# A change to a kernel

A Trainium2 kernel in raw Bass. Each change is traced through the code before it is run; then its result is given, and at the end why.

## The inputs

From the reference program:

~~~python
kernel_name = 'mk_xattn_seq_d4_seqx_r8_95a095'
~~~

The reference program's inputs, by name, type and shape:

~~~text
x: float32 [8, 128, 256]
ctx_2048: float32 [8, 128, 256]
mask_BxS2_bf1: bool [8, 128]
mask_BxS2_ik0: int32 [8, 128]
mask_1x1xSxS2_fc1: float32 [1, 1, 128, 128]
mask_Bx1xSxS2_ff1: float32 [8, 1, 128, 128]
L0_xattn_ln1_w: float32 [256]
L0_xattn_ln1_b: float32 [256]
L0_xattn_q_w: float32 [256, 256]
L0_xattn_q_b: float32 [256]
L0_xattn_k_w: float32 [256, 256]
L0_xattn_k_b: float32 [256]
L0_xattn_v_w: float32 [256, 256]
L0_xattn_v_b: float32 [256]
L0_xattn_cproj_w: float32 [256, 256]
L0_xattn_cproj_b: float32 [256]
L0_xattn_ln2_w: float32 [256]
L0_xattn_ln2_b: float32 [256]
L0_xattn_fc_w: float32 [256, 1024]
L0_xattn_fc_b: float32 [1024]
L0_xattn_proj_w: float32 [1024, 256]
L0_xattn_proj_b: float32 [256]
L1_xattn_q_w: float32 [256, 256]
L1_xattn_q_b: float32 [256]
L1_xattn_kv_w: float32 [256, 512]
L1_xattn_kv_b: float32 [512]
L1_xattn_out_w: float32 [256, 256]
L1_xattn_out_b: float32 [256]
L1_xattn_postnorm_w: float32 [256]
L1_xattn_mlp_w1: float32 [256, 1024]
L1_xattn_mlp_b1: float32 [1024]
L1_xattn_mlp_w2: float32 [1024, 256]
L1_xattn_mlp_b2: float32 [256]
L2_xattn_ln1_scale: float32 [256]
L2_xattn_ln1_offset: float32 [256]
L2_xattn_wq1: float32 [256, 2048]
L2_xattn_bq1: float32 [2048]
L2_xattn_wk1: float32 [256, 2048]
L2_xattn_bk1: float32 [2048]
L2_xattn_wv1: float32 [256, 2048]
L2_xattn_bv1: float32 [2048]
L2_xattn_wo1: float32 [2048, 256]
L2_xattn_bo1: float32 [256]
L2_xattn_bias_k1: float32 [1, 1, 16, 128]
L2_xattn_bias_v1: float32 [1, 1, 16, 128]
L2_xattn_ln2_scale: float32 [256]
L2_xattn_ln2_offset: float32 [256]
L2_xattn_wq2: float32 [256, 2048]
L2_xattn_bq2: float32 [2048]
L2_xattn_wk2: float32 [256, 2048]
L2_xattn_bk2: float32 [2048]
L2_xattn_wv2: float32 [256, 2048]
L2_xattn_bv2: float32 [2048]
L2_xattn_wo2: float32 [2048, 256]
L2_xattn_bo2: float32 [256]
L2_xattn_bias_k2: float32 [1, 1, 16, 128]
L2_xattn_bias_v2: float32 [1, 1, 16, 128]
L2_xattn_ln_mlp_scale: float32 [256]
L2_xattn_ln_mlp_offset: float32 [256]
L2_xattn_w_fc1: float32 [256, 1024]
L2_xattn_b_fc1: float32 [1024]
L2_xattn_w_fc2: float32 [1024, 256]
L2_xattn_b_fc2: float32 [256]
L3_xattn_ln1_s: float32 [256]
L3_xattn_ln1_b: float32 [256]
L3_xattn_w_qkv: float32 [256, 768]
L3_xattn_b_qkv: float32 [768]
L3_xattn_w_ao: float32 [256, 256]
L3_xattn_b_ao: float32 [256]
L3_xattn_ln2_s: float32 [256]
L3_xattn_ln2_b: float32 [256]
L3_xattn_w_q: float32 [256, 256]
L3_xattn_b_q: float32 [256]
L3_xattn_w_kv: float32 [256, 512]
L3_xattn_b_kv: float32 [512]
L3_xattn_w_co: float32 [256, 256]
L3_xattn_b_co: float32 [256]
L3_xattn_ln3_s: float32 [256]
L3_xattn_ln3_b: float32 [256]
L3_xattn_w1: float32 [256, 1024]
L3_xattn_b1: float32 [1024]
L3_xattn_w2: float32 [1024, 256]
L3_xattn_b2: float32 [256]
~~~

## The kernel

This version passes the check below. Parts that the changes do not touch are left out, as marked.

~~~python
import numpy as np
import concourse.bass as bass
from concourse import mybir
from concourse.alu_op_type import AluOpType as ALU
from contextlib import ExitStack, contextmanager
F32 = mybir.dt.float32
F32R = mybir.dt.float32r
ACT = mybir.ActivationFunctionType
AX = mybir.AxisListType
P = 128
B, S, D = 8, 128, 256
H, HD = 16, 16
HK = 128
F = 1024
G = 4
NG = B // G
NS = 2
SB = G // NS
T = SB * S
C = D // P
FC = F // P
HC = P // HD
BANK = 512
BIG = 3.4028234663852886e38
COLS = [("L0_ln1_w", 2), ("L0_ln1_b", 2), ("L0_q_b", 2), ("L0_k_b", 2), ("L0_v_b", 2), ("L0_ln2_w", 2),
# ... lines 26 to 32 left out
NCOL = sum(n for _, n in COLS)
ROWS = ["L0_cproj_b", "L0_proj_b", "L1_out_b", "L1_mlp_b2", "L2_bo1", "L2_bo2", "L2_b_fc2", "L3_b_ao", "L3_b_co",
        "L3_b2"]
WEIGHTS_A = [("L0_q_w", D, D), ("L0_k_w", D, D), ("L0_v_w", D, D), ("L0_cproj_w", D, D), ("L0_fc_w", D, F), ("L0_proj_w", F, D),
             ("L1_q_w", D, D), ("L1_k_w", D, D), ("L1_v_w", D, D), ("L1_out_w", D, D), ("L1_mlp_w1", D, F), ("L1_mlp_w2", F, D)]
WEIGHTS_C = [("L2_w_fc1", D, F), ("L2_w_fc2", F, D), ("L3_w_qkv", D, 3 * D), ("L3_w_ao", D, D), ("L3_w_q", D, D),
             ("L3_w_kv", D, 2 * D), ("L3_w_co", D, D), ("L3_w1", D, F), ("L3_w2", F, D)]
WEIGHT_COLS = sum(k // P * n for _, k, n in WEIGHTS_A)
assert WEIGHT_COLS == sum(k // P * n for _, k, n in WEIGHTS_C)
class Counter:
    def __init__(self, sem, base):
        self.sem, self.base, self.here = sem, base, 0
class Program:
    def __init__(self, nc, ctx, plan):
        self.nc, self.ctx, self.plan, self.found = nc, ctx, plan, {"seed": {}, "events": set()}
        self.engines = {"PE": nc.tensor, "ACT": nc.scalar, "DVE": nc.vector, "POOL": nc.gpsimd, "SP": nc.sync}
        self.counters, self.idle = {}, {}
        self.said = {}
        self.reached = {}
        self.turn, self.step = None, {}
        for name in ["PE", "ACT", "DVE", "POOL"] + list(plan.get("seed", {})):
            self.counter(name)
    def counter(self, name):
        if name not in self.counters:
            sem = self.ctx.enter_context(self.nc.semaphore(f"s_{name}"))
            seed = self.plan.get("seed", {}).get(name, 0)
            if seed:
                self.nc.sync.sem_inc(sem, seed)
            self.counters[name] = Counter(sem, seed)
        return self.counters[name]
    def say(self, name, instr, *events):
        c = self.counter(name)
        by = 1 if name in self.engines else 16
        instr.then_inc(c.sem, by)
        c.here += by
        for event in events:
            self.said[event] = (name, c.here, 0)
            self.found["events"].add(event)
        return instr
    def wait(self, engine, *events):
        most = {}
        for event in events:
            if event not in self.said:
                assert self.turn is None or event not in self.plan.get("events", ()), event
                continue
            name, value, back = self.said[event]
            value -= back * self.step.get(name, 0)
            most[name] = max(most.get(name, value), value)
        for name, value in most.items():
            if self.reached.get((engine, name), value - 1) >= value:
                continue
            self.reached[engine, name] = value
            c = self.counters[name]
            at = c.base + value
            if self.turn is not None and self.step.get(name, 0):
                at = self.turn * self.step[name] + at
            self.engines[engine].wait_ge(c.sem, at)
            if engine == "SP":
                self.wait_ahead(engine)
    def wait_ahead(self, engine):
        if self.turn is None:
            return
        if engine not in self.idle:
            self.idle[engine] = self.ctx.enter_context(self.nc.semaphore(f"idle_{engine}"))
        self.engines[engine].sem_inc(self.idle[engine], 1)
    def everyone(self, but=()):
        for name, c in self.counters.items():
            if name in but or not c.here:
                continue
# ... lines 102 to 104 left out
        keep = {n for n in self.counters if n in but}
        self.said = {e: (n, v + 0, b) for e, (n, v, b) in self.said.items() if n in keep}
        for n, c in self.counters.items():
            if n not in keep:
                c.base, c.here = c.base + c.here, 0
        self.reached = {}
    @contextmanager
    def loop(self, name, turns, but=()):
        self.everyone(but)
        plan = self.plan.get(name, {"step": {}, "said": {}})
        self.step = plan["step"]
        for event, (n, v) in plan["said"].items():
            self.said[event] = (n, v, 1)
        with self.nc.Fori(0, turns) as turn:
            self.turn = turn
            yield turn
        step = {n: c.here for n, c in self.counters.items() if c.here and n not in but}
        assert not self.plan or plan["step"] == step, (name, plan["step"], step)
        self.found[name] = {"step": step, "said": {e: (n, v) for e, (n, v, b) in self.said.items() if not b and n not in but}}
        for n, v in step.items():
            self.found["seed"][n] = max(self.found["seed"].get(n, 0), v)
            self.counters[n].base += (turns - 1) * v
        self.turn, self.step, self.reached = None, {}, {}
        self.said = {e: (n, v, 0) for e, (n, v, b) in self.said.items() if not b}
def staged(n, stages, at=None):
    for t in range(n + max(lag for lag, _ in stages)):
        if at and t in at:
            at[t]()
        for lag, stage in stages:
            if 0 <= t - lag < n:
                stage(t - lag)
def build(nc, ins, out, plan):
    with ExitStack() as ctx:
        p = Program(nc, ctx, plan)
        say, wait = p.say, p.wait
        pe, act, dve, pool, sp = nc.tensor, nc.scalar, nc.vector, nc.gpsimd, nc.sync
        def sb(name, shape, where=ctx, dtype=F32):
            return where.enter_context(nc.sbuf_tensor(name, shape, dtype))
        psum = ctx.enter_context(nc.psum_tensor("psum", [P, 8, BANK], F32))
        def bank(k):
            return psum[:, k, :]
# ... lines 146 to 154 left out
        hT_all = sb("hT_all", [P, C, B * S])
        col, at = {}, 0
        for name, n in COLS:
            col[name] = cols[:, at:at + n]
            at += n
        def row(name):
            return rows[:, ROWS.index(name), :]
        for k in range(2):
            n = min(P, NCOL - k * P)
            say("dma_setup", sp.dma_start(col_rows[0:n, k, :], ins["cols"][k * P:k * P + n, :]), "cols loaded")
        w = {}
        def place_weights(table):
            at = 0
            for name, k, n in table:
                w[name] = weights[:, at:at + k // P * n].rearrange("p (c n) -> p c n", n=n)
                at += k // P * n
        pool.memset(half[:, :], -0.5)
        say("POOL", pool.memset(ident[:, :], 0.0), "ident cleared")
        say("POOL", pool.memset(of_head[:, :], 1.0), "of_head filled")
        wait("POOL", "ident cleared")
        say("POOL", pool.affine_select(out=ident[:, :], in_=ident[:, :], compare_op=ALU.not_equal, fill=1.0,
                                       base=0, pattern=[[-1, P]], channel_multiplier=1), "ident made")
        wait("POOL", "of_head filled")
        say("POOL", pool.affine_select(out=of_head[:, :], in_=of_head[:, :], compare_op=ALU.is_ge, fill=0.0, base=0,
                                       pattern=[[-HD, HC]], channel_multiplier=1), "of_head cut below")
        wait("POOL", "of_head cut below")
        say("POOL", pool.affine_select(out=of_head[:, :], in_=of_head[:, :], compare_op=ALU.is_ge, fill=0.0, base=HD - 1,
                                       pattern=[[HD, HC]], channel_multiplier=-1), "of_head made")
        wait("PE", "ident made")
        wait("PE", "cols loaded")
        for k in range(2):
            n = min(P, NCOL - k * P)
            say("PE", pe.transpose(bank(1)[:, k * P:k * P + n], col_rows[0:n, k, :], ident[0:n, 0:n]), "cols turned")
        wait("DVE", "cols turned")
        say("DVE", dve.tensor_copy(cols[:, :], bank(1)[:, 0:NCOL]), "cols made", "bank 1 drained")
        wait("DVE", "cols made")
        scale16 = float(1.0 / np.sqrt(np.float32(HD)))
        scaleK = float(1.0 / np.sqrt(np.float32(HK)))
        scale_of = {"L0_q_b": scale16, "L1_q_b": 1.0 / HD, "L3_b_q": scale16, "L2_bq1": scaleK, "L2_bq2": scaleK}
        for name, scale in scale_of.items():
            dve.tensor_scalar(col[name], col[name], scale, None, ALU.mult)
        dve.tensor_scalar(col["L3_b_qkv"][:, 0:C], col["L3_b_qkv"][:, 0:C], scale16, None, ALU.mult)
        for j in "12":
            say("DVE", dve.tensor_tensor(col["L2_bk" + j], col["L2_bk" + j], col["L2_bias_k" + j], ALU.subtract), "cols made")
        lin = {"bank": 0, "engine": 0}
        def next_bank(of):
            lin["bank"] += 1
            return of[lin["bank"] % len(of)]
        def next_engine():
            lin["engine"] += 1
            return ("ACT", "DVE")[lin["engine"] % 2]
        ALL = tuple(range(8))
        UPPER = (4, 5, 6, 7)
        LOWER = (0, 1, 2, 3)
        def affine(e, dst, src, scale, bias, *events):
            if e == "ACT":
                i = act.activation(dst, src, ACT.Identity, bias=0.0 if bias is None else bias,
                                   scale=1.0 if scale is None else scale)
            elif bias is None:
                i = dve.tensor_scalar(dst, src, 1.0 if scale is None else scale, None, ALU.mult)
            elif scale is None:
                i = dve.tensor_scalar(dst, src, bias, None, ALU.add)
            else:
                i = dve.tensor_scalar(dst, src, scale, bias, ALU.mult, ALU.add)
            say(e, i, *events)
        def norm(tag, x, batches, xn, st, rms=False):
            eps = 1e-6 if rms else 1e-5
            lo, hi = batches[0], batches[-1] + 1
            mean = st["mv"][:, lo:hi, 0]
            var = st["mv"][:, lo:hi, 1]
            wait("DVE", tag + "x ready")
            for b in batches:
                say("DVE", dve.bn_stats(st["bn"][:, 6 * b:6 * b + 6], x[:, b, :]), tag + "stats")
            wait("DVE", tag + "stats", tag + "ve read")
            p.wait_ahead("DVE")
            for b in batches:
                say("DVE", dve.bn_aggr(st["mv"][:, b, :], st["bn"][:, 6 * b:6 * b + 6]), tag + "moments")
            wait("DVE", tag + "moments")
            if rms:
                say("DVE", dve.tensor_tensor(st["ve"][:, lo:hi], mean, mean, ALU.mult), tag + "mean squared")
                wait("DVE", tag + "mean squared")
                say("DVE", dve.scalar_tensor_tensor(out=st["ve"][:, lo:hi], in0=st["ve"][:, lo:hi], scalar=eps, in1=var,
                                                    op0=ALU.add, op1=ALU.add), tag + "ve")
            else:
                say("DVE", dve.tensor_scalar(st["ve"][:, lo:hi], var, eps, None, ALU.add), tag + "ve")
            wait("POOL", tag + "ve")
            say("POOL", pool.tensor_tensor(st["rstd"][:, lo:hi], st["ve"][:, lo:hi], half[:, 0:hi - lo], ALU.pow),
                tag + "rstd", tag + "ve read")
            wait("DVE", tag + "rstd", tag + "xn turned")
            for b in batches:
                if rms:
                    i = dve.tensor_scalar(xn[:, b, :], x[:, b, :], st["rstd"][:, b:b + 1], None, ALU.mult)
                else:
                    i = dve.tensor_scalar(xn[:, b, :], x[:, b, :], st["mv"][:, b, 0:1], st["rstd"][:, b:b + 1],
                                          ALU.subtract, ALU.mult)
                say("DVE", i, tag + "xn ready", tag + "x normed")
        def to_features(src, ready, turned, dst, dst_ready, dst_free, scale=None, bias=None, banks=ALL, engine=None):
            k = next_bank(banks)
            wait("PE", ready, f"bank {k} drained")
            for c in range(C):
                for b in range(SB):
                    i = pe.transpose(bank(k)[:, (c * SB + b) * P:(c * SB + b + 1) * P], src[:, b, c * P:(c + 1) * P], ident[:, :])
            say("PE", i, f"bank {k} filled", turned)
            e = engine or next_engine()
            wait(e, f"bank {k} filled", *dst_free)
            for c in range(C):
                affine(e, dst[:, c, :], bank(k)[:, c * T:(c + 1) * T], None if scale is None else scale[:, c:c + 1],
                       None if bias is None else bias[:, c:c + 1], dst_ready, f"bank {k} drained")
        def linear_features(wt, src, ready, used, outs, drain, banks=ALL):
            for m in outs[::2]:
                k = next_bank(banks)
                wait("PE", ready, f"bank {k} drained")
                for n in range(2):
                    for c in range(C):
                        i = pe.matmul(bank(k)[:, n * T:(n + 1) * T], wt[:, c, (m + n) * P:(m + n + 1) * P], src[:, c, :],
                                      start=c == 0, stop=c == C - 1)
                say("PE", i, f"bank {k} filled", used)
                drain(m, k)
        def linear_tokens(wt, src, ready, used, banks=ALL):
            k = next_bank(banks)
            wait("PE", ready, f"bank {k} drained")
            for b in range(SB):
                for c in range(C):
                    i = pe.matmul(bank(k)[:, b * D:(b + 1) * D], src[:, c, b * P:(b + 1) * P], wt[:, c, :],
                                  start=c == 0, stop=c == C - 1)
            say("PE", i, f"bank {k} filled", used)
            return k
        class Stream:
            def __init__(self, t, where, n_src):
                def b(name, shape):
                    return sb(t + name, shape, where)
# ... lines 286 to 297 left out
            def fetch(self, turn, k):
                t = self.t
                wait("ACT", t + "x stored", t + "x copied", t + "x normed", t + "x turned", t + "cT used")
                p.wait_ahead("ACT")
                say("ACT", act.copy(self.x[:, :, :], x_all[:, bass.ds(turn * G + k * SB, SB), :]), t + "x ready")
                say("ACT", act.copy(self.cT[:, :, :], ctxT_all[:, :, bass.ds(turn * G * S + k * T, T)]), t + "cT ready")
            def norm(self, x=None, batches=range(SB), rms=False):
                norm(self.t, self.x if x is None else x, list(batches), self.xn, self.st, rms)
            def normed_features(self, scale, bias, banks=ALL):
                t = self.t
                to_features(self.xn, t + "xn ready", t + "xn turned", self.hT, t + "hT ready", [t + "hT used"], scale, bias, banks)
            def residual(self, name):
                t = self.t
                wait("POOL", t + "x ready", t + "xb used", t + "x normed")
                say("POOL", pool.tensor_tensor(self.xb[:, :, :], self.x[:, :, :],
                                               row(name).unsqueeze(1).to_broadcast([P, SB, D]), ALU.add), t + "xb ready", t + "x copied")
            def queries(self, wt, bias, scale, banks=ALL):
                t = self.t
                def drain(m, k):
                    wait("DVE", f"bank {k} filled", t + "qT spread 0", t + "qT spread 1")
                    for n in range(2):
                        affine("DVE", self.qT[:, n, :], bank(k)[:, n * T:(n + 1) * T], scale, bias[:, n:n + 1],
                               t + "qT ready", f"bank {k} drained")
                    self.spread()
                linear_features(wt, self.hT, t + "hT ready", t + "hT used", range(C), drain, banks)
            def spread(self):
                t = self.t
                wait("DVE", t + "qT ready", t + "qm used", t + "aT used")
                for j in range(HC):
                    affine("DVE", self.qm[:, 0, j, :], self.qT[:, 0, :], of_head[:, j:j + 1], None, t + "qm 0 ready", t + "qT spread 0")
                wait("POOL", t + "qT ready", t + "qm used")
                say("POOL", pool.tensor_tensor(self.qm[:, 1, :, :], self.qT[:, 1:2, :].to_broadcast([P, HC, T]),
                                               of_head[:, :].unsqueeze(2).to_broadcast([P, HC, T]), ALU.mult),
                    t + "qm 1 ready", t + "qT spread 1")
            def keys(self, wt, bias, src, ready, used, s, banks=ALL):
                t = self.t
                def drain(m, k):
                    wait("ACT", f"bank {k} filled", t + "kT used")
                    for n in range(2):
                        affine("ACT", self.kT[:, n, s, :], bank(k)[:, n * T:(n + 1) * T], None, bias[:, n:n + 1], t + f"kT {s} ready",
                               f"bank {k} drained")
                linear_features(wt, src, ready, used, range(C), drain, banks)
            def values(self, wt, src, ready, used, s, banks=ALL):
                t = self.t
                k = linear_tokens(wt, src, ready, used, banks)
                wait("ACT", f"bank {k} filled", t + "vaug used")
                affine("ACT", self.vaug[:, s, :, :, 0:HD].rearrange("p b h d -> p (b h) d"),
                       bank(k).rearrange("p (g d) -> p g d", d=HD), None, None, t + "vaug ready", f"bank {k} drained")
            def mlp_up(self, w1, b1, func, outs=range(FC), banks=ALL):
                t = self.t
                def drain(m, k):
                    wait("ACT", f"bank {k} filled", t + "aT used", t + "qm used")
                    for n in range(2):
                        say("ACT", act.activation(self.aT[:, m + n, :], bank(k)[:, n * T:(n + 1) * T], func,
                                                  bias=b1[:, m + n:m + n + 1]), t + "aT ready", f"bank {k} drained")
                linear_features(w1, self.hT, t + "hT ready", t + "hT used", outs, drain, banks)
            def mlp_down(self, w2):
                t = self.t
                k = next_bank(ALL)
                wait("PE", t + "aT ready", f"bank {k} drained")
                for b in range(SB):
                    for c in range(FC):
                        i = pe.matmul(bank(k)[:, b * D:(b + 1) * D], self.aT[:, c, b * P:(b + 1) * P], w2[:, c, :],
                                      start=c == 0, stop=c == FC - 1)
                say("PE", i, f"bank {k} filled", t + "aT used")
                wait("DVE", f"bank {k} filled", t + "xb ready", t + "x copied", t + "x turned", t + "x stored")
                say("DVE", dve.tensor_tensor(self.x[:, :, :], bank(k).rearrange("p (b d) -> p b d", b=SB), self.xb[:, :, :],
                                             ALU.add), t + "x ready", t + "xb used", f"bank {k} drained")
        def attention(streams, sh, n_src, mask_stage, v_bias, w_out, into_xb, after, at):
            per = 8 // n_src
            nk = n_src * S
            n_batch = H // per
            units = [(s, b, k * per // HC, k * per % HC, k % 2) for s in streams for b in range(SB) for k in range(n_batch)]
            def drained(r):
                return f"bank {2 * r} drained", f"bank {2 * r + 1} drained"
            def scores(u):
                s, b, c, h0, r = units[u]
                wait("PE", s.t + f"qm {c} ready", *(s.t + f"kT {n} ready" for n in range(n_src)), *drained(r))
                both = psum[:, 2 * r:2 * r + 2, :].rearrange("p g k -> p (g k)")
                for n in range(per):
                    i = pe.matmul(both[:, n * nk:(n + 1) * nk], s.qm[:, c, h0 + n, b * S:(b + 1) * S],
                                  s.kT[:, c, 0:n_src, b * S:(b + 1) * S], start=True, stop=True)
                say("PE", i, f"banks {r} scored", s.t + "qm used", s.t + "kT used")
# ... lines 381 to 396 left out
            def turn(u):
                v = u % len(sh["tiles"])
                for n in range(2):
                    wait("PE", f"tile {v} exp", f"bank {4 + n} drained")
                    for q in range(4):
                        i = pe.transpose(bank(4 + n)[:, q * P:(q + 1) * P], sh["tiles"][v][:, (4 * n + q) * P:(4 * n + q + 1) * P], ident[:, :])
                    say("PE", i, f"bank {4 + n} filled", f"tile {v} turned")
                    wait("ACT", f"bank {4 + n} filled", f"PT {u % 2} used")
                    say("ACT", act.copy(sh["PT"][:, u % 2, n, :], bank(4 + n)), f"PT {u % 2} {n} ready", f"bank {4 + n} drained")
            def weigh(u):
                s, b, c, h0, _ = units[u]
                if u % n_batch == 0:
                    wait("PE", "bank 6 drained")
                for n in range(per):
                    h = HC * c + h0 + n
                    for src in range(n_src):
                        q = n * n_src + src
                        wait("PE", f"PT {u % 2} {q // 4} ready", s.t + "vaug ready")
                        i = pe.matmul(bank(6)[:, h * 17:(h + 1) * 17], sh["PT"][:, u % 2, q // 4, (q % 4) * P:(q % 4 + 1) * P],
                                      s.vaug[:, src, b, h, :], start=src == 0, stop=src == n_src - 1)
                say("PE", i, "bank 6 filled", f"PT {u % 2} used", s.t + "vaug used")
            def last(stage):
                return lambda u: stage(*units[u][0:2]) if u % n_batch == n_batch - 1 else None
            def divide(s, b):
                t = s.t
                ov = bank(6)[:, 0:H * 17].rearrange("p (h d) -> p h d", d=17)
                wait("DVE", "bank 6 filled", t + "on turned")
                say("DVE", dve.reciprocal(s.rec[:, :].unsqueeze(2), ov[:, :, 16:17]), t + "rec")
                wait("DVE", t + "rec")
                say("DVE", dve.tensor_tensor(s.on[:, :].rearrange("p (h d) -> p h d", d=HD), ov[:, :, 0:HD],
                                             s.rec[:, :].unsqueeze(2).to_broadcast([P, H, HD]), ALU.mult), t + "on ready", "bank 6 drained")
            def features(s, b):
                t = s.t
                wait("PE", t + "on ready", "bank 7 drained")
                for c in range(C):
                    i = pe.transpose(bank(7)[:, c * P:(c + 1) * P], s.on[:, c * P:(c + 1) * P], ident[:, :])
                say("PE", i, "bank 7 filled", t + "on turned")
                wait("DVE", "bank 7 filled", t + f"OT {b} used")
                for c in range(C):
                    affine("DVE", s.OT[:, b, c, :], bank(7)[:, c * P:(c + 1) * P], None, v_bias[:, c:c + 1], t + f"OT {b} ready", "bank 7 drained")
            def project(s, b):
                t = s.t
                wait("PE", t + f"OT {b} ready", "bank 7 drained")
                for c in range(C):
                    i = pe.matmul(bank(7)[:, 0:D], s.OT[:, b, c, :], w_out[:, c, :], start=c == 0, stop=c == C - 1)
                say("PE", i, "bank 7 filled", t + f"OT {b} used")
                wait("DVE", "bank 7 filled", t + "xb ready", *([] if into_xb else [t + "x copied", t + "x turned"]))
                say("DVE", dve.tensor_tensor((s.xb if into_xb else s.x)[:, b, :], bank(7)[:, 0:D], s.xb[:, b, :], ALU.add),
                    t + "x ready", t + "xb used", "bank 7 drained")
                after(s, b)
            staged(len(units), [(2, turn), (0, scores), (0, softmax), (3, weigh), (3, last(divide)), (4, last(features)),
                                (5, last(project))], at)
        def shared_buffers(where, t):
            return {"tiles": [sb(f"{t}tile{k}", [P, 2 * BANK], where) for k in range(3)],
                    "PT": sb(t + "PT", [P, 2, 2, BANK], where), "max": sb(t + "max", [P, 2, 8], where)}
        def block(streams, sh, project_in, n_src, mask_stage, v_bias, w_out, row_out, into_xb, rms, meanwhile, started=False):
            for s in streams[1:] if started else streams:
                s.residual(row_out)
            if not started:
                project_in(streams[0], ALL)
            n_units = NS * SB * 2 * n_src
            at = {2: lambda: project_in(streams[1], UPPER)}
            at.update({n_units + (2 if n_src == 1 else 0) + k: f for k, f in enumerate(meanwhile)})
            attention(streams, sh, n_src, mask_stage, v_bias, w_out, into_xb,
                      lambda s, b: s.norm(s.xb if into_xb else s.x, [b], rms), at)
        class MLP:
            def __init__(self, streams, scale_bias, w1, b1, func, w2, row_out, after=lambda s: None, loaded=()):
                self.streams, self.scale_bias, self.up, self.w2 = streams, scale_bias, (w1, b1, func), w2
                self.row_out, self.after, self.loaded = row_out, after, loaded
            def begin(self, banks=LOWER):
                wait("PE", *self.loaded)
                first = self.streams[0]
                first.residual(self.row_out)
                first.normed_features(*self.scale_bias, banks)
            def meanwhile(self):
                first = self.streams[0]
                return [self.begin] + [lambda outs=outs: first.mlp_up(*self.up, outs, LOWER) for outs in (range(FC // 2), range(FC // 2, FC))]
            def rest(self):
                first, second = self.streams
                second.residual(self.row_out)
                second.normed_features(*self.scale_bias)
                first.mlp_down(self.w2)
                self.after(first)
                second.mlp_up(*self.up)
                second.mlp_down(self.w2)
                self.after(second)
            def all(self):
                self.begin(ALL)
                self.streams[0].mlp_up(*self.up)
                self.rest()
        raw = {f"{n}{k}": sb(f"raw {n}{k}", [P, C, HK]) for n in "qk" for k in range(2)}
        raw["v"], raw["o"] = sb("raw v", [P, C, 2 * HK]), sb("raw o", [P, 2, D])
        def load_qk_weights(j, k, head):
            for n in "qk":
                wait("SP", f"w{n}{k} cut")
                say(f"dma_w{n}{k}", sp.dma_start(raw[f"{n}{k}"][:, :, :], ins[f"w{n}{j}"].rearrange("(c p) n -> p c n", p=P)[:, :, bass.ds(head * HK, HK)]),
                    f"w{n}{k} loaded")
        def load_first(j):
            load_qk_weights(j, 1, 0)
        with ExitStack() as scope:
            streams = [Stream(f"A{k} ", scope, 2) for k in range(NS)]
            sh = shared_buffers(scope, "A ")
            m0 = sb("m0", [P, B, S], scope)
            m1 = sb("m1", [P, B, 2, S], scope)
            m0_raw = sh["tiles"][0][:, 0:B * S // 4].bitcast(mybir.dt.uint8)
            m1_raw = sh["tiles"][1][:, :].bitcast(mybir.dt.int32)
            place_weights(WEIGHTS_A)
            ctx_raw = hT_all[:, :, :].rearrange("p c t -> p (c t)").rearrange("p (b d) -> p b d", b=B)
            say("dma_ctx", sp.dma_start(ctx_raw, ins["ctx"].rearrange("b s d -> s b d")), "ctx loaded")
            say("dma_x", sp.dma_start(x_all[:, :, :], ins["x"].rearrange("b s d -> s b d")), "x loaded")
            late, done = ("L0 attention weights", "L0 MLP weights", "L1 weights"), 0
            for counter, n in zip(late, (4, 6, len(WEIGHTS_A))):
                until = sum(k // P * cols_ for _, k, cols_ in WEIGHTS_A[:n])
                say(counter, sp.dma_start(weights[:, done:until], ins["weights_a"][:, done:until]), counter)
                done = until
                if n == 4:
                    say("dma_setup2", sp.dma_start(m0_raw, ins["mask_bf1"].partition_broadcast(P)), "key masks loaded")
                    say("dma_setup2", sp.dma_start(m1_raw, ins["mask_ik0"].partition_broadcast(P)), "key masks loaded")
                    say("dma_setup2", sp.dma_start(rows[:, :, :].rearrange("p a b -> p (a b)"), ins["rows"].partition_broadcast(P)),
                        "key masks loaded")
            for n in range(B // SB):
                to_features(ctx_raw[:, n * SB:(n + 1) * SB, :], "ctx loaded", "ctx turned", ctxT_all[:, :, n * T:(n + 1) * T], "ctxT ready", [])
            say("POOL", pool.memset(m1[:, :, 1, :], 0.0), "m1 cleared")
            wait("DVE", "key masks loaded")
            dve.tensor_scalar(m0[:, :, :].rearrange("p b s -> p (b s)"), m0_raw, 0.0, -BIG, ALU.is_equal, ALU.mult)
            say("DVE", dve.tensor_scalar(m1[:, :, 0, :], m1_raw.rearrange("p (b s) -> p b s", b=B), 0.0, -BIG, ALU.is_equal,
                                         ALU.mult), "masks made")
            load_first(1)
            with p.loop("A", NG, but=late + ("dma_wq1", "dma_wk1")) as turn:
                for k, s in enumerate(streams):
                    s.fetch(turn, k)
                    s.norm()
                def key_mask(mask, n):
                    def stage(s, b, sc, tv, per, nk, v, drained):
                        i = turn * G + streams.index(s) * SB + b
                        mb = mask[:, bass.ds(i, 1), :].to_broadcast([P, per, nk])
                        say("DVE", dve.tensor_tensor(tv, sc, mb, ALU.add), f"tile {v} masked", *drained)
                    return stage
                def project_in0(s, banks):
                    t = s.t
                    wait("PE", "L0 attention weights")
                    s.normed_features(col["L0_ln1_w"], col["L0_ln1_b"], banks)
                    s.queries(w["L0_q_w"], col["L0_q_b"], scale16, banks)
                    s.keys(w["L0_k_w"], col["L0_k_b"], s.cT, t + "cT ready", t + "cT used", 0, banks)
                    s.values(w["L0_v_w"], s.cT, t + "cT ready", t + "cT used", 0, banks)
                mlp = MLP(streams, (col["L0_ln2_w"], col["L0_ln2_b"]), w["L0_fc_w"], col["L0_fc_b"], ACT.Gelu_apprx_tanh,
                          w["L0_proj_w"], "L0_proj_b", loaded=("L0 MLP weights",))
                block(streams, sh, project_in0, 1, key_mask(m0, 1), col["L0_v_b"], w["L0_cproj_w"], "L0_cproj_b", False, False,
                      mlp.meanwhile())
                mlp.rest()
                def project_in1(s, banks):
                    t = s.t
                    wait("PE", "L1 weights")
                    to_features(s.x, t + "x ready", t + "x turned", s.hT, t + "hT ready", [t + "hT used"], banks=banks)
                    s.queries(w["L1_q_w"], col["L1_q_b"], 1.0 / HD, banks)
                    for n, (src, name) in enumerate(((s.cT, "cT"), (s.hT, "hT"))):
                        s.keys(w["L1_k_w"], col["L1_k_b"], src, f"{t}{name} ready", f"{t}{name} used", n, banks)
                        s.values(w["L1_v_w"], src, f"{t}{name} ready", f"{t}{name} used", n, banks)
                mlp = MLP(streams, (col["L1_postnorm_w"], None), w["L1_mlp_w1"], col["L1_mlp_b1"], ACT.Gelu_apprx_tanh,
                          w["L1_mlp_w2"], "L1_mlp_b2", lambda s: s.norm())
                block(streams, sh, project_in1, 2, key_mask(m1[:, :, :, :].rearrange("p b n s -> p b (n s)"), 2), col["L1_v_b"],
                      w["L1_out_w"], "L1_out_b", True, True, mlp.meanwhile())
                mlp.rest()
                for k, s in enumerate(streams):
                    t = s.t
                    to_features(s.xn, t + "xn ready", t + "xn turned", hT_all[:, :, bass.ds(turn * G * S + k * T, T)], t + "hT_all", [],
                                col["L2_ln1_scale"], col["L2_ln1_offset"], engine="DVE")
                    wait("POOL", t + "x ready")
                    p.wait_ahead("POOL")
                    say("POOL", pool.tensor_tensor(x_all[:, bass.ds(turn * G + k * SB, SB), :], s.x[:, :, :],
                                                   row("L2_bo1").unsqueeze(1).to_broadcast([P, SB, D]), ALU.add), t + "x stored")
        p.everyone()
        place_weights(WEIGHTS_C)
        with ExitStack() as scope:
            NP_ = H // 2
            PIECE = WEIGHT_COLS // (NP_ - 2)
            def b2(name, shape):
                return sb(f"B {name}", shape, scope)
            def parts(name, shape):
                return [sb(f"B {name} {part}", shape, scope, F32R) for part in ("hi", "lo")]
            PASSES = ((0, 0), (0, 1), (1, 0))
            cut = {n: parts(n, [P, 2, t.shape[-1]]) for n, t in raw.items()}
            hT, cT = parts("hT", [P, C, B * S]), parts("cT", [P, C, B * S])
            qT = [b2(f"qT{k}", [P, B * S]) for k in range(2)]
            kT = [b2(f"kT{k}", [P, B * S]) for k in range(2)]
            vv = b2("v", [P, B, 2 * HK])
            tiles = [b2(f"tile{k}", [P, B * S]) for k in range(2)]
            PT = b2("PT", [P, 2, 2, BANK])
            OT = [parts(f"OT{k}", [P, B * S]) for k in range(2)]
            st2 = {n: b2(n, [P, 2, B]) for n in ("max", "own", "sum", "rec")}
            bv = b2("bv", [P, H * HK])
            bcol = b2("bcol", [P, 2, 2])
            bvcol = b2("bvcol", [P, 2])
            norm_st = [{n: b2(n + str(k), shape) for n, shape in (("bn", [P, 6 * SB]), ("mv", [P, SB, 2]), ("ve", [P, SB]), ("rstd", [P, SB]))}
                       for k in range(2)]
            xs, xn = ([t[:, n * SB * D:(n + 1) * SB * D].rearrange("p (b d) -> p b d", b=SB) for t in tiles] for n in range(2))
            def cut_all(src, dst, name):
                for c in range(C):
                    say("ACT", act.copy(dst[0][:, c, :], src[:, c, :]), f"{name} hi")
                    wait("DVE", f"{name} hi")
                    say("DVE", dve.tensor_tensor(dst[1][:, c, :], src[:, c, :], dst[0][:, c, :], ALU.subtract), f"{name} cut")
            def cut_weights(n):
                wait("POOL", f"w{n} loaded", f"{n} projected")
                p.wait_ahead("POOL")
                say("POOL", pool.tensor_copy(cut[n][0][:, :, :], raw[n][:, :, :]), f"w{n} hi")
                wait("POOL", f"w{n} hi")
                say("POOL", pool.tensor_tensor(cut[n][1][:, :, :], raw[n][:, :, :], cut[n][0][:, :, :], ALU.subtract), f"w{n} cut")
            def cross_attention(j):
                def load_qk_biases(k, head):
                    wait("POOL", f"q {k} ready", f"k {k} ready")
                    p.wait_ahead("POOL")
                    pool.tensor_copy(bcol[:, k, 0:1], col[f"L2_bq{j}"][:, bass.ds(head, 1)])
                    say("POOL", pool.tensor_copy(bcol[:, k, 1:2], col[f"L2_bk{j}"][:, bass.ds(head, 1)]), f"bias {k} ready")
                def load_v(turn):
                    wait("SP", "wv cut")
                    say("dma_wv", sp.dma_start(raw["v"][:, :, :], ins[f"wv{j}"].rearrange("(c p) n -> p c n", p=P)[:, :, bass.ds(turn * 2 * HK, 2 * HK)]),
                        "wv loaded")
                def load_o(turn):
                    wait("SP", "wo cut")
                    say("dma_wo", sp.dma_start(raw["o"][:, :, :], ins[f"wo{j}"].rearrange("(h p) n -> p h n", p=P)[:, bass.ds(turn * 2, 2), :]),
                        "wo loaded")
                def load_bias_v(turn):
                    wait("POOL", "OT 0 ready", "OT 1 ready")
                    p.wait_ahead("POOL")
                    say("POOL", pool.tensor_copy(bvcol[:, :], col[f"L2_bias_v{j}"][:, bass.ds(turn * 2, 2)]), "bias_v ready")
# ... lines 622 to 635 left out
                def values(n, turn, b_):
                    wait("PE", "wv cut", f"bank {b_} drained")
                    for k in range(2):
                        for c in range(C):
                            for cp, wp in PASSES:
                                i = pe.matmul(bank(b_)[:, k * 2 * HK:(k + 1) * 2 * HK], cT[cp][:, c, (2 * n + k) * S:(2 * n + k + 1) * S],
                                              cut["v"][wp][:, c, :], start=(c, cp, wp) == (0, 0, 0), stop=c == C - 1 and cp == 1)
                    say("PE", i, f"bank {b_} filled", "v projected")
                    wait("DVE", f"bank {b_} filled", "v 1 weighed")
                    say("DVE", dve.tensor_tensor(vv[:, 2 * n:2 * n + 2, :], bank(b_).rearrange("p (k d) -> p k d", k=2),
                                                 bv[:, bass.ds(turn * 2 * HK, 2 * HK)].unsqueeze(1).to_broadcast([P, 2, 2 * HK]), ALU.add),
                        f"bank {b_} drained", "v ready")
                def scores(h):
                    wait("PE", f"q {1 - h} ready", f"k {1 - h} ready", f"bank {2 * h} drained", f"bank {2 * h + 1} drained")
                    for b in range(B):
                        i = pe.matmul(bank(2 * h + b // 4)[:, (b % 4) * S:(b % 4 + 1) * S], qT[h][:, b * S:(b + 1) * S],
                                      kT[h][:, b * S:(b + 1) * S], start=True, stop=True)
                    say("PE", i, f"bank {2 * h} filled", f"head {h} scored")
# ... lines 654 to 667 left out
                def divide_by_sum(h):
                    own, total, rec = (st2[n][:, h, :] for n in ("own", "sum", "rec"))
                    tv = tiles[h][:, :].rearrange("p (b k) -> p b k", k=S)
                    wait("DVE", f"tile {h} exp")
                    say("DVE", dve.tensor_reduce(total, tv, AX.X, ALU.add), f"keys' sum {h}")
                    wait("DVE", f"keys' sum {h}")
                    say("DVE", dve.tensor_tensor(total, total, own, ALU.add), f"sum {h} ready")
                    wait("DVE", f"sum {h} ready", f"tile {h} divided")
                    say("DVE", dve.reciprocal(rec, total), f"rec {h} ready")
                    wait("POOL", f"rec {h} ready")
                    say("POOL", pool.tensor_tensor(tv, tv, rec.unsqueeze(2).to_broadcast([P, B, S]), ALU.mult), f"tile {h} divided")
                def turn_weights(h):
                    for n in range(2):
                        wait("PE", f"tile {h} divided", f"bank {4 + n} drained")
                        for k in range(4):
                            i = pe.transpose(bank(4 + n)[:, k * P:(k + 1) * P], tiles[h][:, (4 * n + k) * P:(4 * n + k + 1) * P], ident[:, :])
                        say("PE", i, f"bank {4 + n} filled", f"tile {h} turned")
                        wait("ACT", f"bank {4 + n} filled", f"v {h} weighed")
                        say("ACT", act.copy(PT[:, h, n, :], bank(4 + n)), f"PT {h} {n} ready", f"bank {4 + n} drained")
# ... lines 687 to 699 left out
                def output(n, b_):
                    wait("PE", "wo cut", "OT 0 ready", "OT 1 ready", f"bank {b_} drained")
                    for k in range(2):
                        for h in range(2):
                            for op, wp in PASSES:
                                i = pe.matmul(bank(b_)[:, k * D:(k + 1) * D], OT[h][op][:, (2 * n + k) * S:(2 * n + k + 1) * S],
                                              cut["o"][wp][:, h, :], start=(h, op, wp) == (0, 0, 0), stop=h == 1 and op == 1)
                    say("PE", i, f"bank {b_} filled", "o projected")
                    wait("DVE", f"bank {b_} filled", f"x {n} added")
                    say("DVE", dve.tensor_tensor(x_all[:, 2 * n:2 * n + 2, :], x_all[:, 2 * n:2 * n + 2, :],
                                                 bank(b_).rearrange("p (k d) -> p k d", k=2), ALU.add), f"x {n} added", f"bank {b_} drained")
                def pair(turn, first, last):
                    load_qk_weights(j, 0, turn * 2 + 1)
                    load_qk_biases(0, turn * 2 + 1)
# ... lines 714 to 719 left out
                    cut_weights("k0")
                    if first:
                        wait("POOL", "bv loaded")
                        say("POOL", pool.tensor_tensor(bv[:, :], bv[:, :], PT[:, :, :, :].rearrange("p a b c -> p (a b c)"),
# ... lines 724 to 727 left out
                    exponentials(0)
                    if not first:
                        output(0, 4)
                        output(1, 5)
                    project("q", 0, 1, (6, 7))
                    project("k", 0, 1, (4, 5))
                    if not first:
                        output(2, 6)
                        output(3, 7)
# ... lines 737 to 764 left out
                project("k", 1, 0, (2, 3))
                pair(0, True, False)
                with p.loop(f"B{j}", NP_ - 2) as turn:
                    if j == 1:
                        say("weights C", sp.dma_start(weights[:, bass.ds(turn * PIECE, PIECE)], ins["weights_c"][:, bass.ds(turn * PIECE, PIECE)]))
                    pair(turn + 1, False, False)
                pair(NP_ - 1, False, True)
                for n in range(4):
                    output(n, n)
            cross_attention(1)
            load_first(2)
            p.everyone()
            for n in range(B // SB):
                x_, t = xs[n % 2], f"N{n % 2} "
                wait("ACT", t + "x normed")
                say("ACT", act.copy(x_[:, :, :], x_all[:, n * SB:(n + 1) * SB, :]), t + "x ready")
                norm(t, x_, list(range(SB)), xn[n % 2], norm_st[n % 2])
                wait("POOL", t + "x ready")
                pool.tensor_tensor(x_all[:, n * SB:(n + 1) * SB, :], x_all[:, n * SB:(n + 1) * SB, :],
                                   row("L2_bo2").unsqueeze(1).to_broadcast([P, SB, D]), ALU.add)
                to_features(xn[n % 2], t + "xn ready", t + "xn turned", hT_all[:, :, n * T:(n + 1) * T], t + "hT_all", [],
                            col["L2_ln2_scale"], col["L2_ln2_offset"])
            p.everyone()
            cross_attention(2)
        p.everyone()
        with ExitStack() as scope:
            streams = [Stream(f"C{k} ", scope, 1) for k in range(NS)]
            sh = shared_buffers(scope, "C ")
            ms = sb("ms", [P, 2, 1, S], scope)
            mc = sb("mc", [P, 2, B, S], scope)
            mg = sb("mg", [P, 2, G, S], scope)
            say("dma_masks", sp.dma_start(ms[:, 0, 0, :], ins["mask_fc1"]), "masks loaded")
            say("dma_masks", sp.dma_start(mc[:, 0, :, :], ins["mask_ff1"].rearrange("b q k -> q b k")), "masks loaded")
            wait("DVE", "masks loaded")
            for m in (ms, mc):
                say("DVE", dve.tensor_scalar(m[:, 1, :, :], m[:, 0, :, :], 10000.0, -10000.0, ALU.mult, ALU.add), "masks made")
            with p.loop("C", NG) as turn:
                for k, s in enumerate(streams):
                    s.fetch(turn, k)
                    s.norm()
                wait("POOL", "group mask used")
                p.wait_ahead("POOL")
                say("POOL", pool.tensor_copy(mg[:, :, :, :], mc[:, :, bass.ds(turn * G, G), :]), "group mask")
                MLP(streams, (col["L2_ln_mlp_scale"], col["L2_ln_mlp_offset"]), w["L2_w_fc1"], col["L2_b_fc1"], ACT.Gelu,
                    w["L2_w_fc2"], "L2_b_fc2", lambda s: s.norm()).all()
                def float_mask(mask, which):
                    def stage(s, b, sc, tv, per, nk, v, drained):
                        i = which(streams.index(s) * SB + b)
                        wait("DVE", "group mask")
                        say("DVE", dve.tensor_tensor(tv, sc, mask[:, 0, i:i + 1, :].to_broadcast([P, per, S]), ALU.mult),
                            f"tile {v} multiplied", *drained)
                        wait("DVE", f"tile {v} multiplied")
                        say("DVE", dve.tensor_tensor(tv, tv, mask[:, 1, i:i + 1, :].to_broadcast([P, per, S]), ALU.add),
                            f"tile {v} masked", "group mask used")
                    return stage
                def project_self(s, banks):
                    wt, bq, t = w["L3_w_qkv"], col["L3_b_qkv"], s.t
                    s.normed_features(col["L3_ln1_s"], col["L3_ln1_b"], banks)
                    s.queries(wt[:, :, 0:D], bq[:, 0:2], scale16, banks)
                    s.keys(wt[:, :, D:2 * D], bq[:, 2:4], s.hT, t + "hT ready", t + "hT used", 0, banks)
                    s.values(wt[:, :, 2 * D:3 * D], s.hT, t + "hT ready", t + "hT used", 0, banks)
                def project_cross(s, banks):
                    wt, bk, t = w["L3_w_kv"], col["L3_b_kv"], s.t
                    s.normed_features(col["L3_ln2_s"], col["L3_ln2_b"], banks)
                    s.queries(w["L3_w_q"], col["L3_b_q"], scale16, banks)
                    s.keys(wt[:, :, 0:D], bk[:, 0:2], s.cT, t + "cT ready", t + "cT used", 0, banks)
                    s.values(wt[:, :, D:2 * D], s.cT, t + "cT ready", t + "cT used", 0, banks)
                first = streams[0]
                mlp = MLP(streams, (col["L3_ln3_s"], col["L3_ln3_b"]), w["L3_w1"], col["L3_b1"], ACT.Gelu_apprx_tanh,
                          w["L3_w2"], "L3_b2")
                block(streams, sh, project_self, 1, float_mask(ms, lambda i: 0), col["L3_b_qkv"][:, 4:6], w["L3_w_ao"],
                      "L3_b_ao", False, False, [lambda: first.residual("L3_b_co"), lambda: project_cross(first, LOWER)])
                block(streams, sh, project_cross, 1, float_mask(mg, lambda i: i), col["L3_b_kv"][:, 2:4], w["L3_w_co"],
                      "L3_b_co", False, False, mlp.meanwhile(), started=True)
                mlp.rest()
                for k, s in enumerate(streams):
                    wait("SP", s.t + "x ready")
                    say(f"dma_out{k}", sp.dma_start(out.rearrange("b s d -> s b d")[:, bass.ds(turn * G + k * SB, SB), :], s.x[:, :, :]), s.t + "x stored")
        p.everyone()
        return p.found
INPUTS = {
    "x": (B, S, D), "ctx": (B, S, D), "mask_bf1": (B * S,), "mask_ik0": (B * S,), "mask_fc1": (S, S),
    "mask_ff1": (B, S, S), "cols": (NCOL, P), "rows": (len(ROWS) * D,),
    "bv1": (H * HK,), "bv2": (H * HK,), "bias_v1": (H * HK,), "bias_v2": (H * HK,),
    "wq1": (D, H * HK), "wk1": (D, H * HK), "wv1": (D, H * HK), "wo1": (H * HK, D),
    "wq2": (D, H * HK), "wk2": (D, H * HK), "wv2": (D, H * HK), "wo2": (H * HK, D),
    "weights_a": (P, WEIGHT_COLS), "weights_c": (P, WEIGHT_COLS),
}
INPUT_TYPES = {"mask_bf1": mybir.dt.uint8, "mask_ik0": mybir.dt.int32}
def declare_and_build(nc, plan):
    ins = {n: nc.dram_tensor(f"in_{n}", s, INPUT_TYPES.get(n, F32), kind="ExternalInput").ap() for n, s in INPUTS.items()}
    out = nc.dram_tensor("out_0", (B, S, D), F32, kind="ExternalOutput").ap()
    return build(nc, ins, out, plan)
def kernel(**inputs):
    import concourse.bacc as bacc
    from concourse.bass_utils import run_bass_kernel_spmd as run
    plan = declare_and_build(bacc.Bacc("TRN2", target_bir_lowering=False, num_devices=1), {})
    nc = bacc.Bacc("TRN2", target_bir_lowering=False, num_devices=1)
    declare_and_build(nc, plan)
    full = {k.replace("_xattn", ""): np.asarray(v) for k, v in inputs.items()}
    kvw, kvb = full["L1_kv_w"].reshape(D, D, 2), full["L1_kv_b"].reshape(D, 2)
    full["L1_k_w"], full["L1_v_w"], full["L1_k_b"], full["L1_v_b"] = kvw[..., 0], kvw[..., 1], kvb[:, 0], kvb[:, 1]
    arrays = {
        "x": full["x"], "ctx": full["ctx_2048"], "mask_bf1": full["mask_BxS2_bf1"].view(np.uint8).reshape(-1),
        "mask_ik0": full["mask_BxS2_ik0"].reshape(-1), "mask_fc1": full["mask_1x1xSxS2_fc1"].reshape(S, S),
        "mask_ff1": full["mask_Bx1xSxS2_ff1"].reshape(B, S, S),
        "cols": np.concatenate([full[n].reshape(-1, P) for n, _ in COLS]),
        "rows": np.concatenate([full[n].reshape(-1) for n in ROWS]),
    }
    for name, table in (("weights_a", WEIGHTS_A), ("weights_c", WEIGHTS_C)):
        arrays[name] = np.concatenate([full[n].reshape(k // P, P, cols).transpose(1, 0, 2).reshape(P, -1) for n, k, cols in table], axis=1)
    for n in INPUTS:
        if n not in arrays:
            src = full[n] if n in full else full["L2_" + n]
            arrays[n] = src.reshape(INPUTS[n])
    arrays = {f"in_{n}": np.ascontiguousarray(a) for n, a in arrays.items()}
    r = run(nc, [arrays], core_ids=[0])
    return r.results[0]["out_0"]
~~~

## The check

Each version is built for the chip and then run in the instruction-level simulator with its race detector on. The run must end, and the outputs must be finite and agree with the reference within bounds. A version can fail by a data race, a semaphore race, a deadlock, NaN or inf, wrong values, a read of memory that it has not written, or a refusal by the build. The simulator fills memory that was never written with NaN and refuses most reads of bytes that still belong to an earlier tile.

## Change 1, to the kernel above

~~~diff
--- before.py
+++ after.py
@@ -205,6 +205,7 @@
             return ("ACT", "DVE")[lin["engine"] % 2]
         ALL = tuple(range(8))
         UPPER = (4, 5, 6, 7)
+        FEED = {0: 1, 1: 1, 2: 1}
         LOWER = (0, 1, 2, 3)
         def affine(e, dst, src, scale, bias, *events):
             if e == "ACT":
@@ -453,9 +454,10 @@
             for s in streams[1:] if started else streams:
                 s.residual(row_out)
             if not started:
-                project_in(streams[0], ALL)
+                list(project_in(streams[0], ALL))
             n_units = NS * SB * 2 * n_src
-            at = {2: lambda: project_in(streams[1], UPPER)}
+            second = project_in(streams[1], UPPER)
+            at = {k: lambda n=n: [next(second, None) for _ in range(n)] for k, n in FEED.items()}
             at.update({n_units + (2 if n_src == 1 else 0) + k: f for k, f in enumerate(meanwhile)})
             attention(streams, sh, n_src, mask_stage, v_bias, w_out, into_xb,
                       lambda s, b: s.norm(s.xb if into_xb else s.x, [b], rms), at)
@@ -536,7 +538,9 @@
                     t = s.t
                     wait("PE", "L0 attention weights")
                     s.normed_features(col["L0_ln1_w"], col["L0_ln1_b"], banks)
+                    yield
                     s.queries(w["L0_q_w"], col["L0_q_b"], scale16, banks)
+                    yield
                     s.keys(w["L0_k_w"], col["L0_k_b"], s.cT, t + "cT ready", t + "cT used", 0, banks)
                     s.values(w["L0_v_w"], s.cT, t + "cT ready", t + "cT used", 0, banks)
                 mlp = MLP(streams, (col["L0_ln2_w"], col["L0_ln2_b"]), w["L0_fc_w"], col["L0_fc_b"], ACT.Gelu_apprx_tanh,
@@ -548,7 +552,9 @@
                     t = s.t
                     wait("PE", "L1 weights")
                     to_features(s.x, t + "x ready", t + "x turned", s.hT, t + "hT ready", [t + "hT used"], banks=banks)
+                    yield
                     s.queries(w["L1_q_w"], col["L1_q_b"], 1.0 / HD, banks)
+                    yield
                     for n, (src, name) in enumerate(((s.cT, "cT"), (s.hT, "hT"))):
                         s.keys(w["L1_k_w"], col["L1_k_b"], src, f"{t}{name} ready", f"{t}{name} used", n, banks)
                         s.values(w["L1_v_w"], src, f"{t}{name} ready", f"{t}{name} used", n, banks)
@@ -820,20 +826,24 @@
                 def project_self(s, banks):
                     wt, bq, t = w["L3_w_qkv"], col["L3_b_qkv"], s.t
                     s.normed_features(col["L3_ln1_s"], col["L3_ln1_b"], banks)
+                    yield
                     s.queries(wt[:, :, 0:D], bq[:, 0:2], scale16, banks)
+                    yield
                     s.keys(wt[:, :, D:2 * D], bq[:, 2:4], s.hT, t + "hT ready", t + "hT used", 0, banks)
                     s.values(wt[:, :, 2 * D:3 * D], s.hT, t + "hT ready", t + "hT used", 0, banks)
                 def project_cross(s, banks):
                     wt, bk, t = w["L3_w_kv"], col["L3_b_kv"], s.t
                     s.normed_features(col["L3_ln2_s"], col["L3_ln2_b"], banks)
+                    yield
                     s.queries(w["L3_w_q"], col["L3_b_q"], scale16, banks)
+                    yield
                     s.keys(wt[:, :, 0:D], bk[:, 0:2], s.cT, t + "cT ready", t + "cT used", 0, banks)
                     s.values(wt[:, :, D:2 * D], s.cT, t + "cT ready", t + "cT used", 0, banks)
                 first = streams[0]
                 mlp = MLP(streams, (col["L3_ln3_s"], col["L3_ln3_b"]), w["L3_w1"], col["L3_b1"], ACT.Gelu_apprx_tanh,
                           w["L3_w2"], "L3_b2")
                 block(streams, sh, project_self, 1, float_mask(ms, lambda i: 0), col["L3_b_qkv"][:, 4:6], w["L3_w_ao"],
-                      "L3_b_ao", False, False, [lambda: first.residual("L3_b_co"), lambda: project_cross(first, LOWER)])
+                      "L3_b_ao", False, False, [lambda: first.residual("L3_b_co"), lambda: list(project_cross(first, LOWER))])
                 block(streams, sh, project_cross, 1, float_mask(mg, lambda i: i), col["L3_b_kv"][:, 2:4], w["L3_w_co"],
                       "L3_b_co", False, False, mlp.meanwhile(), started=True)
                 mlp.rest()
~~~

### Trace

1. Hunks in order.
 - `FEED = {0: 1, 1: 1, 2: 1}` is a new Python dict in `build`, with no device object.
 - `block`: stream 0's projection is wrapped in `list(...)`. Stream 1's becomes a generator `second`, pulled once at each of ticks 0, 1 and 2 instead of run whole at tick 2. This touches stream 1's hT, qT, qm, kT, vaug and banks 4 to 7.
 - `project_in0`, `project_in1`, `project_self`, `project_cross`: two `yield`s each, after the feature turn and after `queries`.
 - The meanwhile entry `project_cross(first, LOWER)` is wrapped in `list`.
 - No shape, semaphore or allocation is added.

2. Does every piece still get emitted? A function with a `yield` emits nothing when merely called, so each caller must drain it. The printed callers are `block` (stream 0 by `list`, stream 1 by `next`) and the meanwhile lambda (by `list`). With two yields there are three pieces: next 1 ends after features, next 2 after `queries`, and next 3 runs `keys` and `values` to the end, where `next(second, None)` absorbs StopIteration. FEED gives 1+1+1 = 3 pulls, so nothing is lost. For `project_in1` the last piece holds both turns of the `n` loop.

3. Does `staged` call all three keys? It runs `at[t]()` for t from 0 to n+4. For n_src = 1, n = NS*SB*2*1 = 8 and the meanwhile keys start at 10. For n_src = 2, n = 16 and they start at 16. Neither overwrites 0, 1 or 2. `lambda n=n` binds the count, and `second` is the local of that `block` call. In the `started=True` block stream 0 is skipped as before and `second` is still created. Names and pulls are sound.

4. Is stream 1's projection finished before its first use? `units` runs stream 0 first. With n_src = 1, per = 8 and n_batch = 2, so units 0 to 3 are stream 0 and unit 4 is the first of stream 1, at tick 4. With n_src = 2, per = 4, n_batch = 4, and the first is unit 8. Tick 2 emits kT and vaug, as before; qm comes one tick earlier. `scores` waits on `qm {c} ready` and `kT {n} ready`, both already said by then.

5. Which PSUM banks do the early pieces share? They use UPPER = 4..7. During ticks 0 and 1, `scores(u)` writes banks 2r and 2r+1 with r = k % 2, which is 0..3. `turn(0)` at tick 2 comes after `at[2]()` and is the first attention user of 4 and 5. `weigh(0)` on bank 6 is at tick 3, and `features` on bank 7 is later. Each projection helper waits on `bank {k} drained` before writing and on `bank {k} filled` before draining. Then `turn` waits on `bank {4 + n} drained`, `weigh` on `"bank 6 drained"`, `features` on `"bank 7 drained"`. Stream 0's ALL projection, emitted before tick 0, may have used 4..7; its drains were said before tick 0, so tick 0's wait names the right value. The Trainium skill's PSUM page makes two engines on one bank and quadrant a collision; these waits keep PE and the drainers apart per bank.

6. Does the bank rotation shift? `next_bank` is called in the order feature turn, queries, keys, values, and printed `scores`, `turn` and `weigh` never call it. Part of `softmax` is left out and is not relied on; whatever bank is chosen, the helper waits by that number.

7. Tick 0, features: are the inputs there? In the first block of loop A, `s.fetch` and `s.norm()` ran for both streams before `block`. In L1, `"x ready"` for stream 1 was said by the `mlp_down` of `mlp.rest()`. In `project_cross`, `xn ready` comes from `after`, that is `s.norm(...)`, in the last `project` of the preceding attention, whose whole `staged` has been emitted. The PE wait names those events, and the drain waits on `hT used`, last said by stream 1's earlier readers. Nothing of stream 1 is emitted between old and new position, because ticks 0 and 1 serve stream 0 only.

8. Tick 1, `queries`: can an overwrite escape that the waits of ticks 0 and 1 used to cover?
 - qT: DVE waits on `qT spread 0` and `qT spread 1`, covering its own and POOL's earlier reads.
 - qm half 0: DVE waits on `qm used` and `aT used`.
 - qm half 1: POOL waits on `qT ready` and `qm used` but not `aT used`, and the pairing in `mlp_up` suggests that aT and qm share bytes (the allocation is left out). Is the old aT reader ordered? `mlp_down` is an earlier PE instruction than the `queries` matmul. The TensorE page says matmuls complete in program order, and `qT ready` follows DVE's wait on that later `bank filled`. The chain is PE, DVE, POOL and does not pass through stream 0's scores, so the move leaves it whole.

9. Tick 2: `keys` has `kT used`, `values` has `vaug used`, and PE waits on `cT ready` or `hT ready`. Position unchanged. Rewriting hT cannot overtake, since `hT used` is renewed by each `linear_features` or `linear_tokens` that reads hT.

10. Elided waits: `reached` skips a wait only when the same engine already waited for an equal or greater value earlier in emission order. It is rebuilt from the new emission order, so an earlier projection issues any wait that it needs itself. A mark left by a projection is genuinely earlier on that queue than the scores that use it.

11. Can the queues lock up? A wait names an event already said in emission order, or, through `back`, one of the previous turn. Tick 0 adds PE transposes before `scores(0)`, but their producers are emitted before `attention`. POOL's `qm 1` product needs qT, emitted just before it. Emission order therefore remains an order in which every instruction can complete, so no cycle arises.

12. Do the loop counts stay consistent? `declare_and_build` runs twice with the same code, so `plan["step"]` comes from the new order and must equal the second run's counts. The total increments per engine are unchanged by moving pieces. Each engine semaphore has one incrementing engine and DMA counters are untouched, so no wait gains a second source.

13. Operands: no new instruction exists, so no legality question or space change follows. Accumulation groups keep `start=c == 0` per half bank and run one after another on PE, so interleaving with `scores` on banks 0..3 clears nothing of theirs.

14. Weighing: nothing found fails. The riskiest moved access is POOL's write of stream 1's `qm[:, 1]` a tick earlier, closed by `wait("POOL", t + "qT ready", t + "qm used")` with PE's in-order completion. Next is tick 0's use of banks 4 to 7, closed by `wait("PE", ready, f"bank {k} drained")`. The left-out part of `softmax` is the remaining doubt, though stream 0's softmax has no evident claim on stream 1's buffers. The forecast is a pass.

Verdict before the run: it passes the check (chance of passing: 94 in 100).

### Result

The version passed the check.

## Why change 1 passed

A near version failed with a data race:

~~~text
PsumBankConflict: PSUM bank conflict (core 0): PE WRITE(psum) and the earlier Activation READ(psum) both use PSUM bank 6, partitions 0-31, and nothing orders them: the earlier instruction is Activation instruction #548 and engine PE is only synchronized with Activation instructions through #547.
Prior Instruction I-6670 : ACT Activation wait:S[s_PE]>=R[Activation_tmp_6667] out=[dt.float32@C1 vaug_set:[[544, 128], [17, 32], [1, 16]]] in=[dt.float32@psum_set+3072:[[4096, 128], [1, 512]], 0, 1, 0] func=ActivationFunctionType.Identity  update:S[s_ACT]++1
[cut]
~~~

From that version to this one:

~~~diff
--- before.py
+++ after.py
@@ -206,5 +206,5 @@
         ALL = tuple(range(8))
         UPPER = (4, 5, 6, 7)
-        FEED = (2, 3, 4)
+        FEED = {0: 1, 1: 1, 2: 1}
         LOWER = (0, 1, 2, 3)
         def affine(e, dst, src, scale, bias, *events):
@@ -458,5 +458,5 @@
             n_units = NS * SB * 2 * n_src
             second = project_in(streams[1], UPPER)
-            at = {k: lambda: next(second, None) for k in FEED}
+            at = {k: lambda n=n: [next(second, None) for _ in range(n)] for k, n in FEED.items()}
             at.update({n_units + (2 if n_src == 1 else 0) + k: f for k, f in enumerate(meanwhile)})
             attention(streams, sh, n_src, mask_stage, v_bias, w_out, into_xb,
~~~

The easiest place to break is bank 6. `weigh` gathers all heads of a batch there over `n_batch` units, and only the first unit waits: `if u % n_batch == 0:` then `wait("PE", "bank 6 drained")`. Stream 1's projection takes banks from `UPPER`, which holds 6. So every piece that takes bank 6 must be emitted before `weigh(0)` or outside an open batch. `FEED = {0: 1, 1: 1, 2: 1}` pulls all three pieces by tick 2. `weigh` has lag 3, so `weigh(0)` comes at tick 3, and its wait names the projection's last drain of bank 6.

The near version's `FEED = (2, 3, 4)` pulled keys and values at tick 4, between `weigh(0)` and `weigh(1)`. Its message shows the Activation copy into `C1 vaug` reading `psum_set+3072`, which is 6 × 512, bank 6. PE was synchronized only through #547, and the read is #548. The PE writer is not named; it is likely `weigh(1)`, which with `n_batch` = 2 skips the wait. The borrowed bank would also overwrite head sums not yet divided.

The deciding rule is the PSUM page's: two engines on one bank and quadrant must be ordered, reads included. The message applies it. The original kernel was protected by emitting the whole projection at tick 2.

On a chip. No chip run of this version is shown, and a pass in the simulator leaves that open.

The trace in hindsight. The forecast was right. The deciding fact stands in step 5: "`weigh(0)` on bank 6 is at tick 3", after the last pull at tick 2. The same step is false in "`weigh` on `"bank 6 drained"`" as a wait of every unit: it holds only where `u % n_batch == 0`, one unit in 2 or in 4, so the waits alone do not keep bank 6 safe; the ticks do. Step 14 therefore ranks the wrong accesses as riskiest. Step 12 is false in "Each engine semaphore has one incrementing engine": `self.nc.sync.sem_inc(sem, seed)` adds a seed from SP at set-up. The pass settles, for the simulator, the doubt over the left-out part of `softmax` and step 8's guess that aT and qm share bytes raised no race.

To carry over. When projection pieces are spread over the ticks of a staged attention, check that every piece using a shared bank is emitted before the first unit of an accumulation that waits for that bank only once per batch.
